# A change to a kernel

A Trainium2 kernel in raw Bass. Each change is traced through the code before it is run; then its result is given, and at the end why.

## The inputs

From the reference program:

~~~python
kernel_name = 'mk_flamingo_gated_d4_seqx_r8_5f686c'
~~~

The reference program's inputs, by name, type and shape:

~~~text
x: float32 [8, 128, 512]
ctx_4096: float32 [8, 128, 512]
mask_BxSxS2_bk0: bool [8, 128, 128]
g_xattn: float32 [4]
g_ffn: float32 [4]
L0_xattn_position_bias: float32 [32, 128, 128]
L0_xattn_ln_weight: float32 [512]
L0_xattn_w_q: float32 [4096, 512]
L0_xattn_w_k: float32 [4096, 512]
L0_xattn_w_v: float32 [4096, 512]
L0_xattn_w_out: float32 [512, 4096]
L0_ffn_W_base: float32 [512, 512]
L0_ffn_b_base: float32 [512]
L0_ffn_W_router: float32 [8, 512]
L0_ffn_A_stack: float32 [8, 16, 512]
L0_ffn_B_stack: float32 [8, 512, 16]
L1_xattn_Wq: float32 [1536, 512]
L1_xattn_Wk: float32 [384, 512]
L1_xattn_Wv: float32 [384, 512]
L1_xattn_Wo: float32 [512, 1536]
L1_ffn_W_base: float32 [512, 512]
L1_ffn_b_base: float32 [512]
L1_ffn_W_gate: float32 [8, 512]
L1_ffn_A: float32 [8, 16, 512]
L1_ffn_B: float32 [8, 512, 16]
L2_xattn_Wq: float32 [512, 512]
L2_xattn_bq: float32 [512]
L2_xattn_Wk: float32 [512, 512]
L2_xattn_bk: float32 [512]
L2_ffn_weight_q: int32 [512, 512]
L2_ffn_scale: float32 [512, 8]
L2_ffn_zp: float32 [512, 8]
L2_ffn_bias: float32 [512]
L3_xattn_Wq: float32 [512, 512]
L3_xattn_bq: float32 [512]
L3_xattn_Wk: float32 [512, 128]
L3_xattn_bk: float32 [128]
L3_xattn_Wv: float32 [512, 128]
L3_xattn_bv: float32 [128]
L3_xattn_Wo: float32 [512, 512]
L3_xattn_bo: float32 [512]
L3_ffn_w_gate: float32 [256, 512]
L3_ffn_s_wgate: float32 [256]
L3_ffn_w_up: float32 [256, 512]
L3_ffn_s_wup: float32 [256]
L3_ffn_w_down: float32 [512, 256]
L3_ffn_s_wdown: float32 [512]
L3_ffn_inv_gate: float32 [512]
L3_ffn_inv_up: float32 [512]
L3_ffn_inv_inter: float32 [256]
~~~

## The kernel

This version passes the check below. Parts that the changes do not touch are left out, as marked.

~~~python
from contextlib import ExitStack
import concourse.bass as bass
from concourse import mybir
F32 = mybir.dt.float32
F32R = mybir.dt.float32r
BF16 = mybir.dt.bfloat16
U8 = mybir.dt.uint8
U32 = mybir.dt.uint32
I32 = mybir.dt.int32
ALU = mybir.AluOpType
ACT = mybir.ActivationFunctionType
AX_X = mybir.AxisListType.X
P = 128
NB = 8
D = 512
DC = D // P
NPAIR = NB // 2
PT2 = 2 * P
EPS = 1e-5
BIG = 1e30
SUM_FLOOR = 1e-30
H0 = 32
NHP = H0 // 2
NE, RANK = 8, 16
H1, KV1, HD1 = 16, 4, 96
G1 = H1 // KV1
NCH = 3
BLK = P - HD1
# ... lines 29 to 33 left out
QMAX = 127.0
ROUND = 12582912.0
SWIGLU_LIMIT = 10.0
NGROUP = 64
L0F, L1X, L1F, L2X, L2F, L3X, L3F = range(1, 8)
UNITS = 12
PASSES = ((0, 0), (0, 1), (1, 0))
def build(nc, A, out):
    with ExitStack() as ctx:
        sems = {}
        def S(name):
            if name not in sems:
                sems[name] = ctx.enter_context(nc.semaphore(name))
            return sems[name]
        def sb(stack, name, shape, dt=F32):
            return stack.enter_context(nc.sbuf_tensor(name, shape, dt))
        banks2 = [ctx.enter_context(nc.psum_tensor(f"banks{k}", [P, 2, 512], F32)) for k in range(4)]
        def bank(n):
            return banks2[n // 2][:, n % 2, :]
        x_res = sb(ctx, "x_res", [P, NB, D])
        ident = sb(ctx, "ident", [P, P])
        iota8 = sb(ctx, "iota8", [P, NE])
        neg_half = sb(ctx, "neg_half", [P, NB])
        gates = sb(ctx, "gates", [P, 8])
        ln_w = sb(ctx, "ln_w", [P, DC])
        stat = sb(ctx, "stat", [P, NB, 6])
        mv = sb(ctx, "mv", [P, NB, 2])
        ve = sb(ctx, "ve", [P, NB])
        rstd = sb(ctx, "rstd", [P, NB])
        ctx_a = ExitStack()
        xT = [sb(ctx_a, f"xT{l}", [P, DC, NB * P], F32R) for l in range(2)]
        cT = [sb(ctx_a, f"cT{l}", [P, DC, NB * P], F32R) for l in range(2)]
# ... lines 66 to 73 left out
        madd = sb(ctx_a, "madd", [P, NB, P])
# ... lines 75 to 78 left out
        wv_ = {m: [w[:].rearrange("p (c n) -> p c n", c=DC) for w in w_part[m]] for m in "qkv"}
        wo_ = [w[:].rearrange("p (h n) -> p h n", h=2) for w in w_part["o"]]
        c_raw = kT[:].rearrange("p a h t -> p (a h) t")
        x_raw = c_raw.rearrange("p c (a d) -> p (c a) d", d=D)
        mask_raw = sA[:].rearrange("p a b k -> p (a b k)").bitcast(U8)[:, 0:NB * P].rearrange(
            "p (b k) -> p b k", b=NB)
        xr = qT[:].rearrange("p a h t -> p (a h t)").rearrange("p (b d) -> p b d", d=D)
        ms = sb(ctx_a, "ms", [P, NB])
        rr = sb(ctx_a, "rr", [P, NB])
        xw = [vA[:, 1].rearrange("p b n -> p (b n)")[:, k * D:(k + 1) * D].rearrange(
            "p (c t) -> p c t", c=DC) for k in range(2)]
        ctx_a.close()
        ctx_b = ExitStack()
        ctx_f = ExitStack()
# ... lines 93 to 103 left out
        tb = {k: sb(ctx_b, "tb_" + k, [P, D]) for k in ("f0", "f1", "f2", "x3")}
        xn = sb(ctx_b, "xn", [P, 2, D])
# ... lines 106 to 118 left out
        sm = sb(ctx_b, "sm", [P, 3, 8])
        rs = sb(ctx_b, "rs", [P, 3, 8])
        ctx_1 = ExitStack()
        wq1 = sb(ctx_1, "wq1", [P, DC, H1 * HD1])
        wk1 = sb(ctx_1, "wk1", [P, DC, KV1 * HD1])
        wv1 = sb(ctx_1, "wv1", [P, DC, KV1 * HD1])
        wo1 = sb(ctx_1, "wo1", [P, NCH * KV1, D])
        q1 = sb(ctx_1, "q1", [HD1, H1, PT2])
        at1 = sb(ctx_1, "at1", [P, NCH * KV1, PT2])
        k1 = sb(ctx_1, "k1", [HD1, KV1, 2, 2 * P])
        v1 = sb(ctx_1, "v1", [P, 2, 2, KV1 * HD1])
# ... lines 130 to 186 left out
        x_dram = A["x"].rearrange("b s d -> s b d")
        out_dram = out.rearrange("b s d -> s b d")
        def row(ap):
            return ap.rearrange("(a n) -> a n", a=1).to_broadcast([P, ap.shape[0]])
        def pairs(eng, body):
            with eng.Fori(0, NPAIR - 1) as i:
                body(i)
            body(NPAIR - 1)
        def pairs_ahead(eng, body):
            with eng.Fori(0, NPAIR - 1) as i:
                body(i, False)
            body(NPAIR - 1, True)
        block = ctx.enter_context(nc.Block())
        @block.sync
        def _(sp):
            sp.dma_start(x_res[:], x_dram).then_inc(S("x_loaded"), 16)
            sp.dma_start(c_raw, A["ctxT"]).then_inc(S("c_loaded"), 16)
            sp.dma_start(mask_raw, A["mask"].rearrange("b q k -> q b k")).then_inc(S("m_loaded"), 16)
            for k, g in enumerate(("g_xattn", "g_ffn")):
                sp.dma_start(gates[:, 4 * k:4 * k + 4], row(A[g])).then_inc(S("g_loaded"), 16)
            sp.dma_start(ln_w[:], A["ln_w"]).then_inc(S("g_loaded"), 16)
            def load_w(m, n):
                if not (isinstance(n, int) and n == 0):
                    sp.wait_ge(S(f"w{m}_lo"), n)
                sp.dma_start(w_stage[m][:], A[f"w0{m}"][n]).then_inc(S(f"w{m}_ld"), 16)
            def load_bias(n, par):
                if not (isinstance(n, int) and n < 2):
                    sp.wait_ge(S("s_added"), 4 * (n - 1))
                sp.dma_start(pbias[:, par], A["pbias"][n].rearrange("h q k -> q h k")).then_inc(S(f"pb{par}_ld"), 16)
            for m in "kvqo":
                load_w(m, 0)
            load_bias(0, 0)
            load_bias(1, 1)
            load_w("k", 1)
            load_w("q", 1)
            def step(n, par):
                load_w("v", n)
                load_w("o", n)
                load_w("q", n + 1)
                load_w("k", n + 1)
                load_bias(n + 1, 1 - par)
            with sp.Fori(0, (NHP - 2) // 2) as it:
                step(2 * it + 1, 1)
                step(2 * it + 2, 0)
            load_w("v", NHP - 1)
            load_w("o", NHP - 1)
            sp.wait_ge(S("s_done"), 4 * NHP)
            sp.dma_start(x_raw, x_dram).then_inc(S("x_again"), 16)
            sp.wait_ge(S("res"), NB)
            def load_ffn(f):
                w = ffn[f]
                sp.dma_start(w["ra"][:, :, 0:NE], A[f + "r"]).then_inc(S(f + "_ld"), 16)
                sp.dma_start(w["ra"][:, :, NE:], A[f + "a"]).then_inc(S(f + "_ld"), 16)
                sp.dma_start(w["base"][:], A[f + "base"]).then_inc(S(f + "_ld"), 16)
                sp.dma_start(w["up"][:], A[f + "up"]).then_inc(S(f + "_ld"), 16)
            def load_ctx(i):
                sp.dma_start(cTp[:], A["ctxT"][:, :, bass.ds(i * PT2, PT2)]).then_inc(S("cT_ld"), 16)
            load_ffn("f0")
            for k in ("f0", "f1", "f2", "x3"):
                sp.dma_start(tb[k][:], row(A["b_" + k])).then_inc(S("tb_ld"), 16)
            load_ctx(0)
            for t, n in ((wk1, "wk1"), (wv1, "wv1"), (wq1, "wq1"), (wo1, "wo1")):
                sp.dma_start(t[:], A[n]).then_inc(S("x1_ld"), 16)
            load_ffn("f1")
            def next_ctx(n, i):
                sp.wait_ge(S("cT_used"), n)
                load_ctx(i)
# ... lines 254 to 288 left out
        def _(pool):
# ... lines 290 to 292 left out
            pool.drain()
            pool.affine_select(out=ident[:], in_=ident[:], compare_op=ALU.not_equal, fill=1.0, base=0,
                               pattern=[[-1, P]], channel_multiplier=1).then_inc(S("const_ready"), 1)
            for c in range(DC):
                pool.wait_ge(S("c_hi"), c + 1)
                pool.tensor_tensor(cT[1][:, c, :], c_raw[:, c, :], cT[0][:, c, :].bitcast(F32),
                                   ALU.subtract).then_inc(S("c_lo"), 1)
            def split(m, n):
                pool.wait_ge(S(f"w{m}_hi"), n + 1)
                pool.tensor_tensor(w_part[m][1][:], w_stage[m][:], w_part[m][0][:].bitcast(F32),
                                   ALU.subtract).then_inc(S(f"w{m}_lo"), 1)
            split("k", 0)
            split("v", 0)
            for w, (src, dst) in enumerate(((ve, rstd), (ms, rr))):
                pool.wait_ge(S("a_var"), w + 1)
                pool.tensor_tensor(dst[:], src[:], neg_half[:], ALU.pow).then_inc(S("a_rstd"), 1)
            split("q", 0)
            split("k", 1)
            split("q", 1)
# ... lines 312 to 321 left out
            def rsqrt(n):
                pool.wait_ge(S("var_ready"), n + 1)
                pool.tensor_tensor(rstd[:, 0:2], ve[:, 0:2], neg_half[:, 0:2], ALU.pow).then_inc(S("rstd_ready"), 1)
# ... lines 325 to 330 left out
            def ffn_pool(L, t):
                def body(i):
                    add_bias(L, i, t)
                    rsqrt(NPAIR * (L - 1) + i + 1)
                pairs(pool, body)
            def plain_pool(L):
                pairs(pool, lambda i: rsqrt(NPAIR * (L - 1) + i + 1))
# ... lines 338 to 351 left out
            def f3_rsqrt(n):
                pool.wait_ge(S("f3_var"), n + 1)
                pool.tensor_tensor(rstd[:, 2:4], ve[:, 2:4], neg_half[:, 2:4], ALU.pow).then_inc(S("f3_rstd"), 1)
            def f3_smooth(n, j, w):
                pool.wait_ge(S("f3_xh"), 2 * n + j + 1)
                pool.tensor_tensor(xs[:, j, w, :], xh[:, j, :], inv3[:, w, :], ALU.mult).then_inc(S("f3_xs"), 1)
            pool.wait_ge(S("f3_ld"), 9 * 16)
            def x3_pool(i, first, last):
                for u in range(U3):
                    pool.wait_ge(S("x3_rs"), U3 * i + u + 1)
                    pool.tensor_tensor(p3[:, u % 3, 0:4], p3[:, u % 3, 0:4],
                                       rs[:, u % 3, 0:4].unsqueeze(2).to_broadcast([P, 4, P]),
                                       ALU.mult).then_inc(S("x3_p0"), 1)
                    if u == 2:
                        add_bias(L3X, i, tb["x3"])
                    if u == 3 and not first:
                        f3_rsqrt(i - 1)
                    if u == 4 and not last:
                        rsqrt(NPAIR * (L3X - 1) + i + 1)
                    if u >= G3 and not first:
                        f3_smooth(i - 1, (u - G3) // 2, u % 2)
# ... lines 373 to 379 left out
                    f3_smooth(NPAIR - 1, j, w)
        @block.scalar
        def _(act):
            act.wait_ge(S("g_loaded"), 48)
            act.activation(gates[:], gates[:], ACT.Tanh).then_inc(S("gates_ready"), 1)
            act.wait_ge(S("c_loaded"), 16)
            for c in range(DC):
                act.activation(cT[0][:, c, :], c_raw[:, c, :], ACT.Copy).then_inc(S("c_hi"), 1)
            def round_w(m, n, used, count):
                act.wait_ge(S(f"w{m}_ld"), 16 * (n + 1))
                if used:
                    act.wait_ge(S(used), count)
                act.activation(w_part[m][0][:], w_stage[m][:], ACT.Copy).then_inc(S(f"w{m}_hi"), 1)
            def store_unit(p, par, u, order):
                act.wait_ge(S("pj"), UNITS * p + order + 1)
                src = bank(order % 2)
                if u < 8:
                    t = qT if u < 4 else kT
                    h, half = (u % 4) // 2, u % 2
                    act.activation(t[:, par, h, half * 512:(half + 1) * 512], src, ACT.Copy).then_inc(S("pj_out"), 1)
                else:
                    v = u - 8
                    act.activation(vA[:, par, 2 * v:2 * v + 2, :], src.rearrange("p (b n) -> p b n", b=2),
                                   ACT.Copy).then_inc(S("pj_out"), 1)
            round_w("k", 0, None, 0)
            round_w("v", 0, None, 0)
            act.wait_ge(S("c_lo"), DC)
            for u in range(4, 8):
                store_unit(0, 0, u, u - 4)
            round_w("q", 0, None, 0)
            for u in range(8, 12):
                store_unit(0, 0, u, u - 4)
            round_w("k", 1, "pj", 4)
            act.wait_ge(S("xr_used"), NB)
            for u in range(4):
                store_unit(0, 0, u, u + 8)
# ... lines 416 to 422 left out
            def store_pT(p, g):
                act.wait_ge(S("tp"), 4 * p + g + 1)
                act.activation(pTA[:, g % 2, :], bank(4), ACT.Copy).then_inc(S("pT_ready"), 1)
# ... lines 426 to 429 left out
            def head_pair(p, par, proj, last_q):
                def unit(u):
                    if proj:
                        store_unit(p + 1, 1 - par, u, u)
                unit(0)
                exps(p, 0)
                unit(1)
                if proj:
                    round_w("v", p + 1, "pj", UNITS * p + 12)
                round_w("o", p, "o_done", NB * p + 1)
                store_pT(p, 0)
                unit(2)
                exps(p, 1)
                store_at(p, 0)
                unit(3)
                store_pT(p, 1)
                unit(4)
                exps(p, 2)
                store_at(p, 1)
                unit(5)
                if last_q:
                    round_w("q", p + 2, "pj", UNITS * (p + 1) + 4)
                store_pT(p, 2)
                unit(6)
                exps(p, 3)
                store_at(p, 2)
                unit(7)
                store_pT(p, 3)
                unit(8)
                store_at(p, 3)
                unit(9)
                if last_q:
                    round_w("k", p + 2, "pj", UNITS * (p + 1) + 8)
                unit(10)
                unit(11)
# ... lines 465 to 475 left out
                def body(i, last):
                    for j in range(2):
                        act.wait_ge(S(f + "_top"), 2 * i + j + 1)
                        act.activation(e2[:, j, :], m8[:, j, 0:1], ACT.Exp, bias=m8[:, j, 1:2], scale=-1.0)\
                           .then_inc(S(f + "_e2"), 1)
                    for j in range(2):
                        act.wait_ge(S(f + "_hst"), 2 * i + j + 1)
                        act.activation(hsT[:, j, :], bank(2 + j)[:, 256:256 + P], ACT.Copy).then_inc(S(f + "_hsT"), 1)
                    if not last:
                        store_xnT(L, i + 1)
# ... lines 486 to 607 left out
        def _(pe):
            pe.sem_inc(S("o_done"), 1)
            pe.wait_ge(S("const_ready"), 1)
            def unit(p, par, u, order):
                if not (isinstance(p, int) and p == 0 and order < 2):
                    pe.wait_ge(S("pj_out"), UNITS * p + order - 1)
                dst = bank(order % 2)
                if u < 8:
                    w, t = (wv_["q"], xT) if u < 4 else (wv_["k"], cT)
                    h, half = (u % 4) // 2, u % 2
                    n = 0
                    for c in range(DC):
                        for l, r in PASSES:
                            mm = pe.matmul(dst, w[l][:, c, h * P:(h + 1) * P], t[r][:, c, half * 512:(half + 1) * 512],
                                           start=n == 0, stop=n == 3 * DC - 1)
                            n += 1
                else:
                    for k in range(2):
                        b, n = 2 * (u - 8) + k, 0
                        for c in range(DC):
                            for l, r in PASSES:
                                mm = pe.matmul(dst[:, k * PT2:(k + 1) * PT2], cT[l][:, c, b * P:(b + 1) * P],
                                               wv_["v"][r][:, c, :], start=n == 0, stop=n == 3 * DC - 1)
                                n += 1
                mm.then_inc(S("pj"), 1)
            pe.wait_ge(S("c_lo"), DC)
            pe.wait_ge(S("wk_lo"), 1)
            for u in range(4, 8):
                unit(0, 0, u, u - 4)
            pe.wait_ge(S("wv_lo"), 1)
            for u in range(8, 12):
                unit(0, 0, u, u - 4)
            for b in range(NB):
                pe.wait_ge(S("xr_ready"), b + 1)
                if b >= 2:
                    pe.wait_ge(S("xw_ready"), b - 1)
                for c in range(DC):
                    mm = pe.transpose(bank(4 + b % 2)[:, c * P:(c + 1) * P], xr[:, b, c * P:(c + 1) * P], ident[:])
                mm.then_inc(S("xr_used"), 1)
            pe.wait_ge(S("x_split"), NB)
            pe.wait_ge(S("wq_lo"), 1)
            for u in range(4):
                unit(0, 0, u, u + 8)
            def head_pair(p, par, proj):
                def proj_unit(u):
                    if proj:
                        if u % 4 == 0:
                            pe.wait_ge(S(f"w{'qkv'[u // 4]}_lo"), p + 2)
                        unit(p + 1, 1 - par, u, u)
                def scores(g):
                    for t in range(4):
                        b = 4 * (g % 2) + t
                        mm = pe.matmul(bank(2 + g % 2)[:, t * P:(t + 1) * P], qT[:, par, g // 2, b * P:(b + 1) * P],
                                       kT[:, par, g // 2, b * P:(b + 1) * P], start=True, stop=True)
                    mm.then_inc(S("s_done"), 1)
                def turn(g):
                    pe.wait_ge(S("p_ready"), 4 * p + g + 1)
                    for t in range(4):
                        mm = pe.transpose(bank(4)[:, t * P:(t + 1) * P], sA[:, g % 2, t, :], ident[:])
                    mm.then_inc(S("tp"), 1)
                def attend(g):
                    pe.wait_ge(S("pT_ready"), 4 * p + g + 1)
                    pe.wait_ge(S("at_lo"), 4 * p + g + 1)
                    for t in range(4):
                        b = 4 * (g % 2) + t
                        mm = pe.matmul(bank(5)[:, t * P:(t + 1) * P], vA[:, par, b, (g // 2) * P:(g // 2 + 1) * P],
                                       pTA[:, g % 2, t * P:(t + 1) * P], start=True, stop=True)
                    mm.then_inc(S("pv"), 1)
                pe.wait_ge(S("pj_out"), UNITS * (p + 1))
                scores(0)
                proj_unit(0)
                proj_unit(1)
                scores(1)
                turn(0)
                proj_unit(2)
                attend(0)
                proj_unit(3)
                scores(2)
                turn(1)
                proj_unit(4)
                attend(1)
                proj_unit(5)
                scores(3)
                turn(2)
                proj_unit(6)
                attend(2)
                proj_unit(7)
                turn(3)
                proj_unit(8)
                attend(3)
                for u in range(9, 12):
                    proj_unit(u)
                pe.wait_ge(S("at_lo"), 4 * p + 5)
                pe.wait_ge(S("wo_lo"), p + 1)
                for b in range(NB):
                    pe.wait_ge(S("o_added"), NB * p + b + 1)
                    n = 0
                    for h in range(2):
                        for l, r in PASSES:
                            mm = pe.matmul(bank(6 + b % 2), atT[l][:, h, b * P:(b + 1) * P], wo_[r][:, h, :],
                                           start=n == 0, stop=n == 5)
                            n += 1
                    mm.then_inc(S("o_done"), 1)
            with pe.Fori(0, (NHP - 2) // 2) as it:
                head_pair(2 * it, 0, True)
                head_pair(2 * it + 1, 1, True)
            head_pair(NHP - 2, 0, True)
            head_pair(NHP - 1, 1, False)
            def turn_half(L, i, j):
                pe.wait_ge(S("xn_ready"), NB * (L - 1) + 2 * i + j + 1)
                for c in range(DC):
                    mm = pe.transpose(bank(j)[:, c * P:(c + 1) * P], xn[:, j, c * P:(c + 1) * P], ident[:])
                mm.then_inc(S("tr"), 1)
            def turn_xn(L, i, free=False):
                if not free:
                    pe.wait_ge(S("res"), NB * L)
                for j in range(2):
                    turn_half(L, i, j)
            def wait_xnT(L, i, j):
                pe.wait_ge(S("xnT_ready"), NB * (L - 1) + 2 * i + j + 1)
            def ffn_pe(L, f):
                w = ffn[f]
                def body(i, last):
                    for j in range(2):
                        wait_xnT(L, i, j)
                        for c in range(DC):
                            mm = pe.matmul(bank(2 + j)[:, 0:NE + P], xnT[:, c, j * P:(j + 1) * P], w["ra"][:, c, :],
                                           start=c == 0, stop=c == DC - 1)
                        mm.then_inc(S(f + "_ra"), 1)
                    for j in range(2):
                        pe.wait_ge(S("res"), NB * L + 2 * i + j - 1)
                        for c in range(DC):
                            pe.matmul(bank(4 + j), xnT[:, c, j * P:(j + 1) * P], w["base"][:, c, :],
                                      start=c == 0, stop=False)
                    for j in range(2):
                        pe.wait_ge(S(f + "_hs"), 2 * i + j + 1)
                        pe.transpose(bank(2 + j)[:, 256:256 + P], hs[:, j, :], ident[:]).then_inc(S(f + "_hst"), 1)
                    if not last:
                        turn_xn(L, i + 1, True)
                    for j in range(2):
                        pe.wait_ge(S(f + "_hsT"), 2 * i + j + 1)
                        pe.matmul(bank(4 + j), hsT[:, j, :], w["up"][:], start=False, stop=True).then_inc(S(f + "_out"), 1)
                turn_xn(L, 0)
                pe.wait_ge(S(f + "_ld"), 64)
                pairs_ahead(pe, body)
            def x1_pe(i, last):
                pe.wait_ge(S("cT_ld"), 16 * (i + 1))
                for n in range(NCH):
# ... lines 756 to 781 left out
                def scores(kv, b):
                    for h in range(G1):
                        mm = pe.matmul(bank(2 + 2 * b + h // 2)[:, (h % 2) * PT2:(h % 2 + 1) * PT2],
                                       q1[:, G1 * kv + h, b * P:(b + 1) * P], k1[:, kv, b, :], start=True, stop=True)
                    mm.then_inc(S("x1_s"), 1)
# ... lines 787 to 896 left out
                def scores(u):
                    j, g = u // G3, u % G3
                    for half in range(2):
                        pe.matmul(banks2[2 - u % 2][:, half, :], q3[:, g, j * P:(j + 1) * P],
                                  kbd[:, j, 4 * half:4 * half + 4, :], start=True, stop=True).then_inc(S("x3_s"), 1)
# ... lines 902 to 995 left out
        def _(dve):
            dve.sem_inc(S("at_lo"), 1)
            dve.sem_inc(S("o_added"), 2)
            dve.wait_ge(S("m_loaded"), 16)
            dve.tensor_scalar(madd[:], mask_raw, -1.0, BIG, ALU.add, ALU.mult)
            dve.wait_ge(S("x_loaded"), 16)
            for b in range(NB):
                dve.bn_stats(stat[:, b, :], x_res[:, b, :])
            dve.drain()
            for b in range(NB):
                dve.bn_aggr(mv[:, b, :], stat[:, b, :])
            dve.drain()
            dve.tensor_scalar(ve[:], mv[:, :, 1], EPS, None, ALU.add).then_inc(S("a_var"), 1)
            dve.wait_ge(S("a_rstd"), 1)
            for b in range(NB):
                dve.tensor_scalar(x_res[:, b, :], x_res[:, b, :], mv[:, b, 0:1], rstd[:, b:b + 1], ALU.subtract, ALU.mult)
            dve.drain()
            for b in range(NB):
                dve.tensor_tensor_reduce(out=xr[:, b, :], in0=x_res[:, b, :], in1=x_res[:, b, :], scale=1.0, scalar=0.0,
                                         op0=ALU.mult, op1=ALU.add, accum_out=rr[:, b:b + 1])
            dve.drain()
            dve.tensor_scalar(ms[:], rr[:], 1.0 / D, EPS, ALU.mult, ALU.add).then_inc(S("a_var"), 1)
            dve.wait_ge(S("a_rstd"), 2)
            for b in range(NB):
                dve.tensor_scalar(xr[:, b, :], x_res[:, b, :], rr[:, b:b + 1], None, ALU.mult).then_inc(S("xr_ready"), 1)
            dve.wait_ge(S("g_loaded"), 48)
            for b in range(NB):
                dve.wait_ge(S("xr_used"), b + 1)
                t = xw[b % 2]
                dve.tensor_tensor(t, bank(4 + b % 2).rearrange("p (c t) -> p c t", c=DC),
                                  ln_w[:].unsqueeze(2).to_broadcast([P, DC, P]), ALU.mult).then_inc(S("xw_ready"), 1)
                dve.drain()
                dve.tensor_copy(xT[0][:, :, b * P:(b + 1) * P], t)
                dve.drain()
                dve.tensor_tensor(xT[1][:, :, b * P:(b + 1) * P], t, xT[0][:, :, b * P:(b + 1) * P].bitcast(F32),
                                  ALU.subtract).then_inc(S("x_split"), 1)
            def head_pair(p, par, it):
                def scores(g):
                    s, h, hb = sA[:, g % 2], g // 2, g % 2
                    if g == 0:
                        dve.wait_ge(S(f"pb{par}_ld"), 16 * (it + 1))
                    dve.wait_ge(S("s_done"), 4 * p + g + 1)
                    dve.tensor_tensor(s, bank(2 + g % 2).rearrange("p (t k) -> p t k", t=4),
                                      pbias[:, par, h, :].unsqueeze(1).to_broadcast([P, 4, P]), ALU.add)\
                       .then_inc(S("s_added"), 1)
                    dve.drain()
                    for t in range(4):
                        e = dve.tensor_tensor_reduce(out=s[:, t, :], in0=s[:, t, :], in1=madd[:, 4 * hb + t, :], scale=-1.0,
                                                     scalar=0.1 * BIG, op0=ALU.add, op1=ALU.min,
                                                     accum_out=nmA[:, g % 2, t:t + 1])
                    e.then_inc(S("m_ready"), 1)
                def norm(g):
                    dve.wait_ge(S("e_done"), 4 * p + g + 1)
                    dve.tensor_scalar(rsA[:, g % 2], smA[:, g % 2], SUM_FLOOR, None, ALU.max)
                    dve.drain()
                    dve.reciprocal(rsA[:, g % 2], rsA[:, g % 2])
                    dve.drain()
                    for t in range(4):
                        e = dve.tensor_scalar(sA[:, g % 2, t, :], sA[:, g % 2, t, :], rsA[:, g % 2, t:t + 1], None, ALU.mult)
                    e.then_inc(S("p_ready"), 1)
                def rest(g):
                    dve.wait_ge(S("at_hi"), 4 * p + g + 1)
                    at = slice((g % 2) * 512, (g % 2 + 1) * 512)
                    dve.tensor_tensor(atT[1][:, g // 2, at], bank(5), atT[0][:, g // 2, at].bitcast(F32), ALU.subtract)\
                       .then_inc(S("at_lo"), 1)
                scores(0)
                norm(0)
                for g in range(1, 4):
                    scores(g)
                    norm(g)
                    rest(g - 1)
                rest(3)
                for b in range(NB):
                    dve.wait_ge(S("o_done"), NB * p + b + 2)
                    dve.tensor_tensor(x_res[:, b, :], bank(6 + b % 2), x_res[:, b, :], ALU.add).then_inc(S("o_added"), 1)
            with dve.Fori(0, (NHP - 2) // 2) as it:
                head_pair(2 * it, 0, it)
                head_pair(2 * it + 1, 1, it)
            head_pair(NHP - 2, 0, (NHP - 2) // 2)
            head_pair(NHP - 1, 1, (NHP - 2) // 2)
            dve.wait_ge(S("x_again"), 16)
            dve.wait_ge(S("gates_ready"), 1)
            dve.drain()
            for b in range(NB):
                dve.scalar_tensor_tensor(out=x_res[:, b, :], in0=x_res[:, b, :], scalar=gates[:, 0:1], in1=x_raw[:, b, :],
                                         op0=ALU.mult, op1=ALU.add).then_inc(S("res"), 1)
            def ln_stats(b0, k=0, done="var_ready"):
                for j in range(2):
                    dve.bn_stats(stat[:, k + j, :], x_res[:, b0 + j, :])
                dve.drain()
                for j in range(2):
                    dve.bn_aggr(mv[:, k + j, :], stat[:, k + j, :])
                dve.drain()
                dve.tensor_scalar(ve[:, k:k + 2], mv[:, k:k + 2, 1], EPS, None, ALU.add).then_inc(S(done), 1)
            def ln_apply(n, b0):
                dve.wait_ge(S("rstd_ready"), n + 1)
                if not (isinstance(n, int) and n == 0):
                    dve.wait_ge(S("tr"), 2 * n)
                for j in range(2):
                    dve.tensor_scalar(xn[:, j, :], x_res[:, b0 + j, :], mv[:, j, 0:1], rstd[:, j:j + 1],
                                      ALU.subtract, ALU.mult).then_inc(S("xn_ready"), 1)
            def next_stats(i):
                ln_stats(2 * i + 2 if not isinstance(i, int) else (2 * i + 2) % NB)
            def next_apply(L, i):
                ln_apply(NPAIR * (L - 1) + i + 1, 2 * i + 2 if not isinstance(i, int) else (2 * i + 2) % NB)
            def update(i, j, src, gate, add):
                dve.scalar_tensor_tensor(out=x_res[:, 2 * i + j, :], in0=src, scalar=gates[:, gate:gate + 1], in1=add,
                                         op0=ALU.mult, op1=ALU.add).then_inc(S("res"), 1)
            dve.drain()
            ln_stats(0)
            ln_apply(0, 0)
            dve.wait_ge(S("tb_ld"), 64)
            for k, g in (("f0", 4), ("f1", 5), ("f2", 6), ("x3", 3)):
                dve.tensor_scalar(tb[k][:], tb[k][:], gates[:, g:g + 1], None, ALU.mult)
            dve.drain().then_inc(S("tb_ready"), 1)
            def ffn_dve(L, f, gate, scaling):
                def body(i):
                    next_stats(i)
# ... lines 1114 to 1149 left out
            def recip_scale(k, n):
                dve.reciprocal(rs[:, k, 0:n], sm[:, k, 0:n])
                return dve.drain()
# ... lines 1153 to 1162 left out
                def norm(kv, b):
                    dve.wait_ge(S("x1_e"), 8 * i + 2 * kv + b + 1)
                    recip_scale(b, G1)
                    for h in range(G1):
                        e = dve.tensor_scalar(p1[:, b, h, :], p1[:, b, h, :], rs[:, b, h:h + 1], None, ALU.mult)
                    e.then_inc(S("x1_p"), 1)
# ... lines 1169 to 1229 left out
            def f3_max(i, j, w):
                dve.wait_ge(S("f3_xs"), 4 * i + 2 * j + w + 1)
                dve.tensor_reduce(am[:, j, w:w + 1], xs[:, j, w, :], AX_X, ALU.max, apply_absolute_value=True)
            def f3_scales(i):
                scales(xsc[:, i], rsc[:], am[:])
# ... lines 1235 to 1371 left out
            pairs_ahead(dve, x2_dve)
            pairs(dve, f2_dve)
            dve.wait_ge(S("x3_ld"), 7 * 16)
            dve.wait_ge(S("kmask_ready"), 1)
            dve.tensor_scalar(bq3[:], bq3[:], float(HD3) ** -0.5, None, ALU.mult).then_inc(S("bias_scaled"), 1)
            dve.wait_ge(S("f3_ld"), 9 * 16)
            dve.tensor_scalar(sd3[:], sd3[:], gates[:, 7:8], None, ALU.mult)
# ... lines 1379 to 1405 left out
def kernel(**inputs):
# ... lines 1407 to 1409 left out
    I = {k: np.asarray(v) for k, v in inputs.items()}
    def chunks(w):
        return w.reshape(-1, P, w.shape[1]).transpose(1, 0, 2)
    def columns(v):
        return v.reshape(-1, P).T
    def heads(w):
        return w.reshape(NHP, 2 * P, DC, P).transpose(0, 3, 2, 1).reshape(NHP, P, DC * 2 * P)
    def packed(w):
        w = w.reshape(-1, G1, NCH, BLK, D)
        return np.concatenate([w[:, 0:NCH].reshape(-1, NCH, HD1, D), w[:, G1 - 1]], axis=2).reshape(-1, D)
    mask = I["mask_BxSxS2_bk0"]
# ... lines 1421 to 1450 left out
    for name, a in arrays.items():
        a = np.ascontiguousarray(a)
        sent[f"in_{name}"] = a
        aps[name] = nc.dram_tensor(f"in_{name}", a.shape, mybir.dt.from_np(a.dtype), kind="ExternalInput").ap()
    out = nc.dram_tensor("out_x", (NB, P, D), F32, kind="ExternalOutput").ap()
# ... lines 1456 to 1459 left out
~~~

## The check

Each version is built for the chip and then run in the instruction-level simulator with its race detector on. The run must end, and the outputs must be finite and agree with the reference within bounds. A version can fail by a data race, a semaphore race, a deadlock, NaN or inf, wrong values, a read of memory that it has not written, or a refusal by the build. The simulator fills memory that was never written with NaN and refuses most reads of bytes that still belong to an earlier tile.

## Change 1, to the kernel above

~~~diff
--- before.py
+++ after.py
@@ -79,14 +79,14 @@
         wv_ = {m: [w[:].rearrange("p (c n) -> p c n", c=DC) for w in w_part[m]] for m in "qkv"}
         wo_ = [w[:].rearrange("p (h n) -> p h n", h=2) for w in w_part["o"]]
         c_raw = kT[:].rearrange("p a h t -> p (a h) t")
-        x_raw = c_raw.rearrange("p c (a d) -> p (c a) d", d=D)
         mask_raw = sA[:].rearrange("p a b k -> p (a b k)").bitcast(U8)[:, 0:NB * P].rearrange(
             "p (b k) -> p b k", b=NB)
         xr = qT[:].rearrange("p a h t -> p (a h t)").rearrange("p (b d) -> p b d", d=D)
+        rv = sb(ctx_a, "rv", [P, NB])
         ms = sb(ctx_a, "ms", [P, NB])
         rr = sb(ctx_a, "rr", [P, NB])
         xw = [vA[:, 1].rearrange("p b n -> p (b n)")[:, k * D:(k + 1) * D].rearrange(
-            "p (c t) -> p c t", c=DC) for k in range(2)]
+            "p (c t) -> p c t", c=DC) for k in range(4)]
         ctx_a.close()
         ctx_b = ExitStack()
         ctx_f = ExitStack()
@@ -123,6 +123,9 @@
         wk1 = sb(ctx_1, "wk1", [P, DC, KV1 * HD1])
         wv1 = sb(ctx_1, "wv1", [P, DC, KV1 * HD1])
         wo1 = sb(ctx_1, "wo1", [P, NCH * KV1, D])
+        ctx_x = ExitStack()
+        x_raw = sb(ctx_x, "x_raw", [P, NB, D])
+        ctx_x.close()
         q1 = sb(ctx_1, "q1", [HD1, H1, PT2])
         at1 = sb(ctx_1, "at1", [P, NCH * KV1, PT2])
         k1 = sb(ctx_1, "k1", [HD1, KV1, 2, 2 * P])
@@ -199,12 +202,6 @@
         block = ctx.enter_context(nc.Block())
         @block.sync
         def _(sp):
-            sp.dma_start(x_res[:], x_dram).then_inc(S("x_loaded"), 16)
-            sp.dma_start(c_raw, A["ctxT"]).then_inc(S("c_loaded"), 16)
-            sp.dma_start(mask_raw, A["mask"].rearrange("b q k -> q b k")).then_inc(S("m_loaded"), 16)
-            for k, g in enumerate(("g_xattn", "g_ffn")):
-                sp.dma_start(gates[:, 4 * k:4 * k + 4], row(A[g])).then_inc(S("g_loaded"), 16)
-            sp.dma_start(ln_w[:], A["ln_w"]).then_inc(S("g_loaded"), 16)
             def load_w(m, n):
                 if not (isinstance(n, int) and n == 0):
                     sp.wait_ge(S(f"w{m}_lo"), n)
@@ -213,10 +210,20 @@
                 if not (isinstance(n, int) and n < 2):
                     sp.wait_ge(S("s_added"), 4 * (n - 1))
                 sp.dma_start(pbias[:, par], A["pbias"][n].rearrange("h q k -> q h k")).then_inc(S(f"pb{par}_ld"), 16)
-            for m in "kvqo":
-                load_w(m, 0)
+            for c in range(DC):
+                sp.dma_start(c_raw[:, c, :], A["ctxT"][:, c, :]).then_inc(S(f"c{c}_loaded"), 16)
+            load_w("k", 0)
+            for k in range(NPAIR):
+                sp.dma_start(x_res[:, 2 * k:2 * k + 2, :], x_dram[:, 2 * k:2 * k + 2, :]).then_inc(S(f"x{k}_loaded"), 16)
+            load_w("v", 0)
+            load_w("q", 0)
+            for k, g in enumerate(("g_xattn", "g_ffn")):
+                sp.dma_start(gates[:, 4 * k:4 * k + 4], row(A[g])).then_inc(S("g_loaded"), 16)
+            sp.dma_start(ln_w[:], A["ln_w"]).then_inc(S("g_loaded"), 16)
+            sp.dma_start(mask_raw, A["mask"].rearrange("b q k -> q b k")).then_inc(S("m_loaded"), 16)
             load_bias(0, 0)
             load_bias(1, 1)
+            load_w("o", 0)
             load_w("k", 1)
             load_w("q", 1)
             def step(n, par):
@@ -230,9 +237,7 @@
                 step(2 * it + 2, 0)
             load_w("v", NHP - 1)
             load_w("o", NHP - 1)
-            sp.wait_ge(S("s_done"), 4 * NHP)
-            sp.dma_start(x_raw, x_dram).then_inc(S("x_again"), 16)
-            sp.wait_ge(S("res"), NB)
+            sp.wait_ge(S("pj"), UNITS * (NHP - 1) + 4)
             def load_ffn(f):
                 w = ffn[f]
                 sp.dma_start(w["ra"][:, :, 0:NE], A[f + "r"]).then_inc(S(f + "_ld"), 16)
@@ -245,9 +250,11 @@
             for k in ("f0", "f1", "f2", "x3"):
                 sp.dma_start(tb[k][:], row(A["b_" + k])).then_inc(S("tb_ld"), 16)
             load_ctx(0)
+            load_ffn("f1")
+            sp.wait_ge(S("pj"), UNITS * NHP)
+            sp.dma_start(x_raw[:], x_dram).then_inc(S("x_again"), 16)
             for t, n in ((wk1, "wk1"), (wv1, "wv1"), (wq1, "wq1"), (wo1, "wo1")):
                 sp.dma_start(t[:], A[n]).then_inc(S("x1_ld"), 16)
-            load_ffn("f1")
             def next_ctx(n, i):
                 sp.wait_ge(S("cT_used"), n)
                 load_ctx(i)
@@ -293,19 +300,16 @@
             pool.drain()
             pool.affine_select(out=ident[:], in_=ident[:], compare_op=ALU.not_equal, fill=1.0, base=0,
                                pattern=[[-1, P]], channel_multiplier=1).then_inc(S("const_ready"), 1)
-            for c in range(DC):
-                pool.wait_ge(S("c_hi"), c + 1)
-                pool.tensor_tensor(cT[1][:, c, :], c_raw[:, c, :], cT[0][:, c, :].bitcast(F32),
-                                   ALU.subtract).then_inc(S("c_lo"), 1)
             def split(m, n):
                 pool.wait_ge(S(f"w{m}_hi"), n + 1)
                 pool.tensor_tensor(w_part[m][1][:], w_stage[m][:], w_part[m][0][:].bitcast(F32),
                                    ALU.subtract).then_inc(S(f"w{m}_lo"), 1)
             split("k", 0)
+            pool.wait_ge(S("a_var"), 1)
+            for src, dst in ((ve, rstd), (ms, rr)):
+                e = pool.tensor_tensor(dst[:], src[:], neg_half[:], ALU.pow)
+            e.then_inc(S("a_rstd"), 1)
             split("v", 0)
-            for w, (src, dst) in enumerate(((ve, rstd), (ms, rr))):
-                pool.wait_ge(S("a_var"), w + 1)
-                pool.tensor_tensor(dst[:], src[:], neg_half[:], ALU.pow).then_inc(S("a_rstd"), 1)
             split("q", 0)
             split("k", 1)
             split("q", 1)
@@ -380,10 +384,8 @@
                     f3_smooth(NPAIR - 1, j, w)
         @block.scalar
         def _(act):
-            act.wait_ge(S("g_loaded"), 48)
-            act.activation(gates[:], gates[:], ACT.Tanh).then_inc(S("gates_ready"), 1)
-            act.wait_ge(S("c_loaded"), 16)
             for c in range(DC):
+                act.wait_ge(S(f"c{c}_loaded"), 16)
                 act.activation(cT[0][:, c, :], c_raw[:, c, :], ACT.Copy).then_inc(S("c_hi"), 1)
             def round_w(m, n, used, count):
                 act.wait_ge(S(f"w{m}_ld"), 16 * (n + 1))
@@ -402,13 +404,18 @@
                     act.activation(vA[:, par, 2 * v:2 * v + 2, :], src.rearrange("p (b n) -> p b n", b=2),
                                    ACT.Copy).then_inc(S("pj_out"), 1)
             round_w("k", 0, None, 0)
-            round_w("v", 0, None, 0)
             act.wait_ge(S("c_lo"), DC)
             for u in range(4, 8):
                 store_unit(0, 0, u, u - 4)
+            round_w("v", 0, None, 0)
             round_w("q", 0, None, 0)
             for u in range(8, 12):
+                for b in (2 * (u - 8), 2 * (u - 8) + 1):
+                    act.wait_ge(S("xw_ready"), b + 1)
+                    act.activation(xT[0][:, :, b * P:(b + 1) * P], xw[b % 4], ACT.Copy).then_inc(S("x_hi"), 1)
                 store_unit(0, 0, u, u - 4)
+            act.wait_ge(S("g_loaded"), 48)
+            act.activation(gates[:], gates[:], ACT.Tanh).then_inc(S("gates_ready"), 1)
             round_w("k", 1, "pj", 4)
             act.wait_ge(S("xr_used"), NB)
             for u in range(4):
@@ -617,6 +624,8 @@
                     h, half = (u % 4) // 2, u % 2
                     n = 0
                     for c in range(DC):
+                        if isinstance(p, int) and p == 0 and order == 0:
+                            pe.wait_ge(S("c_lo"), c + 1)
                         for l, r in PASSES:
                             mm = pe.matmul(dst, w[l][:, c, h * P:(h + 1) * P], t[r][:, c, half * 512:(half + 1) * 512],
                                            start=n == 0, stop=n == 3 * DC - 1)
@@ -630,25 +639,25 @@
                                                wv_["v"][r][:, c, :], start=n == 0, stop=n == 3 * DC - 1)
                                 n += 1
                 mm.then_inc(S("pj"), 1)
-            pe.wait_ge(S("c_lo"), DC)
             pe.wait_ge(S("wk_lo"), 1)
             for u in range(4, 8):
                 unit(0, 0, u, u - 4)
-            pe.wait_ge(S("wv_lo"), 1)
             for u in range(8, 12):
+                for b in (2 * (u - 8), 2 * (u - 8) + 1):
+                    pe.wait_ge(S("xr_ready"), b + 1)
+                    if b >= 2:
+                        pe.wait_ge(S("xw_ready"), b - 1)
+                    for c in range(DC):
+                        mm = pe.transpose(bank(4 + b % 2)[:, c * P:(c + 1) * P], xr[:, b, c * P:(c + 1) * P], ident[:])
+                    mm.then_inc(S("xr_used"), 1)
+                if u == 8:
+                    pe.wait_ge(S("wv_lo"), 1)
                 unit(0, 0, u, u - 4)
-            for b in range(NB):
-                pe.wait_ge(S("xr_ready"), b + 1)
-                if b >= 2:
-                    pe.wait_ge(S("xw_ready"), b - 1)
-                for c in range(DC):
-                    mm = pe.transpose(bank(4 + b % 2)[:, c * P:(c + 1) * P], xr[:, b, c * P:(c + 1) * P], ident[:])
-                mm.then_inc(S("xr_used"), 1)
             pe.wait_ge(S("x_split"), NB)
             pe.wait_ge(S("wq_lo"), 1)
             for u in range(4):
                 unit(0, 0, u, u + 8)
-            def head_pair(p, par, proj):
+            def head_pair(p, par, proj, last=False):
                 def proj_unit(u):
                     if proj:
                         if u % 4 == 0:
@@ -700,7 +709,10 @@
                 pe.wait_ge(S("at_lo"), 4 * p + 5)
                 pe.wait_ge(S("wo_lo"), p + 1)
                 for b in range(NB):
-                    pe.wait_ge(S("o_added"), NB * p + b + 1)
+                    if last and b >= 2:
+                        pe.wait_ge(S("res"), b - 1)
+                    else:
+                        pe.wait_ge(S("o_added"), NB * p + b + 1)
                     n = 0
                     for h in range(2):
                         for l, r in PASSES:
@@ -712,7 +724,7 @@
                 head_pair(2 * it, 0, True)
                 head_pair(2 * it + 1, 1, True)
             head_pair(NHP - 2, 0, True)
-            head_pair(NHP - 1, 1, False)
+            head_pair(NHP - 1, 1, False, True)
             def turn_half(L, i, j):
                 pe.wait_ge(S("xn_ready"), NB * (L - 1) + 2 * i + j + 1)
                 for c in range(DC):
@@ -747,7 +759,7 @@
                     for j in range(2):
                         pe.wait_ge(S(f + "_hsT"), 2 * i + j + 1)
                         pe.matmul(bank(4 + j), hsT[:, j, :], w["up"][:], start=False, stop=True).then_inc(S(f + "_out"), 1)
-                turn_xn(L, 0)
+                turn_xn(L, 0, L == L0F)
                 pe.wait_ge(S(f + "_ld"), 64)
                 pairs_ahead(pe, body)
             def x1_pe(i, last):
@@ -996,40 +1008,63 @@
         def _(dve):
             dve.sem_inc(S("at_lo"), 1)
             dve.sem_inc(S("o_added"), 2)
-            dve.wait_ge(S("m_loaded"), 16)
-            dve.tensor_scalar(madd[:], mask_raw, -1.0, BIG, ALU.add, ALU.mult)
-            dve.wait_ge(S("x_loaded"), 16)
+            for c in range(DC):
+                dve.wait_ge(S("c_hi"), c + 1)
+                dve.tensor_tensor(cT[1][:, c, :], c_raw[:, c, :], cT[0][:, c, :].bitcast(F32),
+                                  ALU.subtract).then_inc(S("c_lo"), 1)
             for b in range(NB):
+                if b % 2 == 0:
+                    dve.wait_ge(S(f"x{b // 2}_loaded"), 16)
                 dve.bn_stats(stat[:, b, :], x_res[:, b, :])
             dve.drain()
             for b in range(NB):
                 dve.bn_aggr(mv[:, b, :], stat[:, b, :])
             dve.drain()
-            dve.tensor_scalar(ve[:], mv[:, :, 1], EPS, None, ALU.add).then_inc(S("a_var"), 1)
+            dve.tensor_scalar(ve[:], mv[:, :, 1], EPS, None, ALU.add)
+            dve.drain()
+            dve.reciprocal(rv[:], ve[:])
+            dve.drain()
+            dve.tensor_tensor(ms[:], mv[:, :, 1], rv[:], ALU.mult)
+            dve.drain()
+            dve.tensor_scalar(ms[:], ms[:], EPS, None, ALU.add).then_inc(S("a_var"), 1)
             dve.wait_ge(S("a_rstd"), 1)
             for b in range(NB):
                 dve.tensor_scalar(x_res[:, b, :], x_res[:, b, :], mv[:, b, 0:1], rstd[:, b:b + 1], ALU.subtract, ALU.mult)
-            dve.drain()
-            for b in range(NB):
-                dve.tensor_tensor_reduce(out=xr[:, b, :], in0=x_res[:, b, :], in1=x_res[:, b, :], scale=1.0, scalar=0.0,
-                                         op0=ALU.mult, op1=ALU.add, accum_out=rr[:, b:b + 1])
-            dve.drain()
-            dve.tensor_scalar(ms[:], rr[:], 1.0 / D, EPS, ALU.mult, ALU.add).then_inc(S("a_var"), 1)
-            dve.wait_ge(S("a_rstd"), 2)
-            for b in range(NB):
+                dve.drain()
                 dve.tensor_scalar(xr[:, b, :], x_res[:, b, :], rr[:, b:b + 1], None, ALU.mult).then_inc(S("xr_ready"), 1)
             dve.wait_ge(S("g_loaded"), 48)
+            def x_lo(b):
+                dve.wait_ge(S("x_hi"), b + 1)
+                dve.tensor_tensor(xT[1][:, :, b * P:(b + 1) * P], xw[b % 4], xT[0][:, :, b * P:(b + 1) * P].bitcast(F32),
+                                  ALU.subtract).then_inc(S("x_split"), 1)
             for b in range(NB):
                 dve.wait_ge(S("xr_used"), b + 1)
-                t = xw[b % 2]
-                dve.tensor_tensor(t, bank(4 + b % 2).rearrange("p (c t) -> p c t", c=DC),
+                if b >= 4:
+                    dve.wait_ge(S("x_split"), b - 3)
+                dve.tensor_tensor(xw[b % 4], bank(4 + b % 2).rearrange("p (c t) -> p c t", c=DC),
                                   ln_w[:].unsqueeze(2).to_broadcast([P, DC, P]), ALU.mult).then_inc(S("xw_ready"), 1)
+                if b >= 1:
+                    x_lo(b - 1)
+            x_lo(NB - 1)
+            dve.wait_ge(S("m_loaded"), 16)
+            dve.tensor_scalar(madd[:], mask_raw, -1.0, BIG, ALU.add, ALU.mult)
+            dve.drain()
+            def ln_stats(b0, k=0, done="var_ready"):
+                for j in range(2):
+                    dve.bn_stats(stat[:, k + j, :], x_res[:, b0 + j, :])
                 dve.drain()
-                dve.tensor_copy(xT[0][:, :, b * P:(b + 1) * P], t)
+                for j in range(2):
+                    dve.bn_aggr(mv[:, k + j, :], stat[:, k + j, :])
                 dve.drain()
-                dve.tensor_tensor(xT[1][:, :, b * P:(b + 1) * P], t, xT[0][:, :, b * P:(b + 1) * P].bitcast(F32),
-                                  ALU.subtract).then_inc(S("x_split"), 1)
-            def head_pair(p, par, it):
+                dve.tensor_scalar(ve[:, k:k + 2], mv[:, k:k + 2, 1], EPS, None, ALU.add).then_inc(S(done), 1)
+            def ln_apply(n, b0):
+                dve.wait_ge(S("rstd_ready"), n + 1)
+                if not (isinstance(n, int) and n == 0):
+                    dve.wait_ge(S("tr"), 2 * n)
+                for j in range(2):
+                    dve.tensor_scalar(xn[:, j, :], x_res[:, b0 + j, :], mv[:, j, 0:1], rstd[:, j:j + 1],
+                                      ALU.subtract, ALU.mult).then_inc(S("xn_ready"), 1)
+            def head_pair(p, par, it, last=False):
                 def scores(g):
                     s, h, hb = sA[:, g % 2], g // 2, g % 2
                     if g == 0:
@@ -1064,36 +1099,40 @@
                     scores(g)
                     norm(g)
                     rest(g - 1)
-                rest(3)
-                for b in range(NB):
-                    dve.wait_ge(S("o_done"), NB * p + b + 2)
-                    dve.tensor_tensor(x_res[:, b, :], bank(6 + b % 2), x_res[:, b, :], ALU.add).then_inc(S("o_added"), 1)
+                if last:
+                    def begin_sum(b):
+                        dve.scalar_tensor_tensor(out=x_res[:, b, :], in0=x_res[:, b, :], scalar=gates[:, 0:1],
+                                                 in1=x_raw[:, b, :], op0=ALU.mult, op1=ALU.add)
+                    dve.wait_ge(S("x_again"), 16)
+                    for b in range(NB // 2):
+                        begin_sum(b)
+                    rest(3)
+                    for b in range(NB // 2, NB):
+                        begin_sum(b)
+                    dve.drain()
+                    for b in range(NB):
+                        dve.wait_ge(S("o_done"), NB * p + b + 2)
+                        dve.scalar_tensor_tensor(out=x_res[:, b, :], in0=bank(6 + b % 2), scalar=gates[:, 0:1],
+                                                 in1=x_res[:, b, :], op0=ALU.mult, op1=ALU.add).then_inc(S("res"), 1)
+                        if b == 3:
+                            ln_stats(0)
+                        if b == 5:
+                            ln_apply(0, 0)
+                else:
+                    rest(3)
+                    for b in range(NB):
+                        dve.wait_ge(S("o_done"), NB * p + b + 2)
+                        dve.tensor_tensor(x_res[:, b, :], bank(6 + b % 2), x_res[:, b, :], ALU.add).then_inc(S("o_added"), 1)
             with dve.Fori(0, (NHP - 2) // 2) as it:
                 head_pair(2 * it, 0, it)
                 head_pair(2 * it + 1, 1, it)
             head_pair(NHP - 2, 0, (NHP - 2) // 2)
-            head_pair(NHP - 1, 1, (NHP - 2) // 2)
-            dve.wait_ge(S("x_again"), 16)
             dve.wait_ge(S("gates_ready"), 1)
-            dve.drain()
-            for b in range(NB):
-                dve.scalar_tensor_tensor(out=x_res[:, b, :], in0=x_res[:, b, :], scalar=gates[:, 0:1], in1=x_raw[:, b, :],
-                                         op0=ALU.mult, op1=ALU.add).then_inc(S("res"), 1)
-            def ln_stats(b0, k=0, done="var_ready"):
-                for j in range(2):
-                    dve.bn_stats(stat[:, k + j, :], x_res[:, b0 + j, :])
-                dve.drain()
-                for j in range(2):
-                    dve.bn_aggr(mv[:, k + j, :], stat[:, k + j, :])
-                dve.drain()
-                dve.tensor_scalar(ve[:, k:k + 2], mv[:, k:k + 2, 1], EPS, None, ALU.add).then_inc(S(done), 1)
-            def ln_apply(n, b0):
-                dve.wait_ge(S("rstd_ready"), n + 1)
-                if not (isinstance(n, int) and n == 0):
-                    dve.wait_ge(S("tr"), 2 * n)
-                for j in range(2):
-                    dve.tensor_scalar(xn[:, j, :], x_res[:, b0 + j, :], mv[:, j, 0:1], rstd[:, j:j + 1],
-                                      ALU.subtract, ALU.mult).then_inc(S("xn_ready"), 1)
+            dve.wait_ge(S("tb_ld"), 64)
+            for k, g in (("f0", 4), ("f1", 5), ("f2", 6), ("x3", 3)):
+                e = dve.tensor_scalar(tb[k][:], tb[k][:], gates[:, g:g + 1], None, ALU.mult)
+            e.then_inc(S("tb_ready"), 1)
+            head_pair(NHP - 1, 1, (NHP - 2) // 2, True)
             def next_stats(i):
                 ln_stats(2 * i + 2 if not isinstance(i, int) else (2 * i + 2) % NB)
             def next_apply(L, i):
@@ -1101,13 +1140,6 @@
             def update(i, j, src, gate, add):
                 dve.scalar_tensor_tensor(out=x_res[:, 2 * i + j, :], in0=src, scalar=gates[:, gate:gate + 1], in1=add,
                                          op0=ALU.mult, op1=ALU.add).then_inc(S("res"), 1)
-            dve.drain()
-            ln_stats(0)
-            ln_apply(0, 0)
-            dve.wait_ge(S("tb_ld"), 64)
-            for k, g in (("f0", 4), ("f1", 5), ("f2", 6), ("x3", 3)):
-                dve.tensor_scalar(tb[k][:], tb[k][:], gates[:, g:g + 1], None, ALU.mult)
-            dve.drain().then_inc(S("tb_ready"), 1)
             def ffn_dve(L, f, gate, scaling):
                 def body(i):
                     next_stats(i)
~~~

### Trace

1. The hunks, in order.
 - Buffers: `x_raw` leaves the `kT` alias. `rv` [P,8] is new and `xw` grows from 2 to 4 views of `vA[:,1]`.
 - Stack `ctx_x`: `x_raw` [P,8,512] sits after `wo1`, is closed at once, and so shares bytes with `q1`.
 - SP: chunked `c{c}_loaded` and `x{k}_loaded`. The late loads move from `s_done`/`res` waits to `pj` waits, and `load_ffn("f1")` moves up.
 - Pool: loses the cT subtraction. Both `pow` ops share one `a_rstd`.
 - ACT: waits per chunk, writes `xT[0]` and increments `x_hi`. Tanh moves later.
 - PE: per-chunk `c_lo` waits, transposes interleaved with the v units, `res` waits in the last pair, and the first `turn_xn` free.
 - DVE: cT subtraction, variance formula, `x_lo`, a late mask, and a last pair that folds gate, residual and layer norm.

2. Start-up chain. Does it cycle? ACT needs `c0_loaded`..`c3_loaded` and gives `c_hi` 1..4. DVE then gives `c_lo` 1..4. ACT rounds wk before `act.wait_ge(S("c_lo"), DC)`, so Pool's `split("k", 0)` is fed. Pool then waits `a_var` 1, which DVE gives after the x loads, and SP has no wait before those. PE's unit of order 0 waits `c_lo` c+1 before chunk c, and later units follow in program order. `kT` is stored only after `c_lo` 4, when both readers of `c_raw` are done. No cycle.

3. Is the second statistic still right? The old `ms` was the mean of the squared normalised row plus EPS. The new one is var·(1/(var+EPS))+EPS, the same quantity. Each DVE step has a drain. `a_var` comes on the last op, after `ve` was drained. The increment on Pool's second `pow` waits for all eight cores (the GPSIMD page of the Trainium skill), and each core does its share of the first before the second. `a_rstd` 1 therefore covers `rstd` and `rr`.

4. The `xw` ring. `vA[:,1]` has 8·256 = 2048 floats, which is four slots of 512, so k = 3 ends exactly at 2048.
 - b=0: PE transposes to bank 4, `xr_used` 1, DVE writes slot 0, `xw_ready` 1.
 - b=1: slot 1, then `x_lo(0)` waits `x_hi` 1, which ACT gives after `xw_ready` 1.
 - b=4: slot 0 again. `x_split` ≥ 1 implies that ACT's read (through `x_hi` 1) and DVE's read are done.
 - b=7: slot 3 after `x_split` 4, then `x_lo(7)`.
 PE rewrites bank 4 at b=2 only after `xw_ready` 1.
 Could ACT and PE block each other? Order 6 needs `pj_out` 5, given by unit 8's store after `xw_ready` 2. That needs only b=0 and b=1, which are already transposed. It closes.

5. The mask now is read after `x_lo`. `sA` is first overwritten by DVE's own `scores(0)`, after `dve.drain()`. Closed.

6. The last pair, p = 15. `o_added` ends at 2+8·15 = 122. PE's b=0 and b=1 ask for 121 and 122. b=2 asks for `res` 1, given once DVE has read bank 6 at b=0. At b=3 DVE waits `o_done` 125, which needs PE's wait on `res` 2, so the writes of `x_res[0]` and `x_res[1]` are complete before `ln_stats(0)`. Algebra: gate·old + raw + gate·o equals gate·(old+o) + raw. `gates_ready` is waited on before the tb scaling and this pair. Closed.

7. The moved late loads. Formerly `sp.wait_ge(S("res"), NB)` held every load into `ctx_b` and `ctx_1` until phase A was over. Now `sp.wait_ge(S("pj"), UNITS * (NHP - 1) + 4)` = 184 holds the first group. What is dead at 184? Order 0 to 3 of pass 15 are the q units, so the readers of `xT` are done. Orders 4 to 11 still read `cT` in PE's `unit`, for k and for v.

8. Where do these loads go? `ctx_a.close()` precedes `ctx_b`, so the new stack reuses phase A's bytes. `ctx_a` starts with `xT[0]`, `xT[1]`, 16384 bytes each, so 32768 bytes; `cT` fills the next 32768. The first group, from printed shapes at four bytes:
 - one ffn set: ra 4·136·4 = 2176, base 4·512·4 = 8192, up 512·4 = 2048, so 12416; f0 and f1 make 24832;
 - `tb`: 4·2048 = 8192, total 33024;
 - `cTp`: 4·256·4 = 4096, total 37120.
 37120 exceeds 32768 by 4352, so this group cannot fit in `xT`. f0 and f1 are distinct, since both are loaded with no wait for f0's use. The declarations of `ffn` and `cTp` are left out, and the element type of four bytes there is inferred. `xn` (4096) also lies in `ctx_b`.

9. Could the excess fall on other dead bytes past `cT`? At 184 wq's stage and parts are clearly dead there, and their place is left out. The natural contiguous stack puts the excess on `cT[0]`, which PE reads for units 4 to 11 while SP's DMA writes. No wait stands between: after 184 SP issues `load_ffn("f0")`, tb, `load_ctx(0)`, f1 with none.

10. The second group, after `pj` 192: `x_raw` and the x1 weights. wq1 24576, wk1 6144, wv1 6144, wo1 24576 and `x_raw` 16384 make 77824 contiguous bytes above `ctx_b`. `ctx_b` and `ctx_f` hold at least 37120 plus `xn` 4096, so the block ends near 119040 or beyond if the ffn sets lie below. Dead at 192: `xT` and `cT` 65536, and q, k, v stages and parts 36864, 102400 in all. Par-0 halves of `qT`, `kT`, `vA` are dead too, but each is followed by its live par-1 half. So a contiguous block to 119040 would need live bytes: `qT`, `kT`, `vA` of par 1, the o weights or `atT` are still used by the last pair. `wait_ge(S("pj"), UNITS * NHP)` orders none of those reads. This is the second place where the sum does not fit.

11. Space and legality. `rv` adds 32 bytes, and the full total cannot be formed from the printed lines. `scalar_tensor_tensor` takes one PSUM input, which is legal. ACT reading SBUF and writing `xT[0]` is legal.

12. Weighing. The semaphore chains close. What remains is early DMA into reused phase A bytes: 37120 bytes released by a wait that frees 32768, then 77824 more before the last pair ends. Step 8's overlap would be met first, as unordered DMA writes against PE reads of `cT`. Exact addresses are unseen, which leaves some chance of a pass. The forecast is a data race.

Verdict before the run: it fails with a data race (chance of passing: 35 in 100).

### Result

The version failed with a data race.

~~~text
RaceCondition: Single-core race (core 0)
WRITE(tb_x3) without proper synchronization with prior op READ(cT0) which is PE instruction #4331, but this WRITE is only synchronized with PE instructions through #4320. The current op is SDMA packets on HWDGE queue of SP (qSPDynamicHW) engines 0,1,2,3,4,5,6,7,8,9,10,11,12,13,14,15 (#99 on engine 0).
Prior Instruction I-3007 :  PE Matmult out=[dt.float32@banks0_set:[[1024, 128], [1, 512]]] in=[dt.float32r@cT0_set:[[4096, 128], [1, 512]], dt.float32r@w_k1_set:[[1024, 128], [1, 128]]] start_tensor_calc=False stop_tensor_calc=False tile_size=(128, 128) tile_position=(0, 0) 
Current Instruction I-145 :  SP DMACopy out=[dt.float32@tb_x3_set:[[512, 128], [1, 512]]] in=[dt.float32@in_b_x3_set:[[0, 128], [1, 512]]] queue=qSPDynamicHW mode=Copy oob_is_err=True cce_op=AluOpType.bypass single_packet=False ant_dge_precooked=True  update:S[tb_ld]+=16
~~~

## Trying a fix

Steps 8 and 9 found this: `tb_x3` is the overflow, `cT0` the victim, PE #4331 the unordered read beyond #4320. The `tb` loads must wait for `pj` 192. Step 10's loads likely need later waits: `s_done` for `x_raw` in `kT`, `res` for the weights.

~~~diff
--- before.py
+++ after.py
@@ -80,4 +80,5 @@
         wo_ = [w[:].rearrange("p (h n) -> p h n", h=2) for w in w_part["o"]]
         c_raw = kT[:].rearrange("p a h t -> p (a h) t")
+        x_raw = c_raw.rearrange("p c (a d) -> p (c a) d", d=D)
         mask_raw = sA[:].rearrange("p a b k -> p (a b k)").bitcast(U8)[:, 0:NB * P].rearrange(
             "p (b k) -> p b k", b=NB)
@@ -124,7 +125,4 @@
         wv1 = sb(ctx_1, "wv1", [P, DC, KV1 * HD1])
         wo1 = sb(ctx_1, "wo1", [P, NCH * KV1, D])
-        ctx_x = ExitStack()
-        x_raw = sb(ctx_x, "x_raw", [P, NB, D])
-        ctx_x.close()
         q1 = sb(ctx_1, "q1", [HD1, H1, PT2])
         at1 = sb(ctx_1, "at1", [P, NCH * KV1, PT2])
@@ -248,10 +246,12 @@
                 sp.dma_start(cTp[:], A["ctxT"][:, :, bass.ds(i * PT2, PT2)]).then_inc(S("cT_ld"), 16)
             load_ffn("f0")
+            sp.wait_ge(S("pj"), UNITS * NHP)
             for k in ("f0", "f1", "f2", "x3"):
                 sp.dma_start(tb[k][:], row(A["b_" + k])).then_inc(S("tb_ld"), 16)
             load_ctx(0)
             load_ffn("f1")
-            sp.wait_ge(S("pj"), UNITS * NHP)
-            sp.dma_start(x_raw[:], x_dram).then_inc(S("x_again"), 16)
+            sp.wait_ge(S("s_done"), 4 * NHP)
+            sp.dma_start(x_raw, x_dram).then_inc(S("x_again"), 16)
+            sp.wait_ge(S("res"), NB)
             for t, n in ((wk1, "wk1"), (wv1, "wv1"), (wq1, "wq1"), (wo1, "wo1")):
                 sp.dma_start(t[:], A[n]).then_inc(S("x1_ld"), 16)
~~~

At `pj` 192 PE has finished with `xT` and `cT`, where the first group likely ends. `s_done` 64 follows the last read of `kT` and precedes DVE's wait for `x_again`, so no cycle arises; `res` 8 follows every reader of phase A. The `x_raw` alias takes no new space. The chief risk is `cTp` lying beyond `cT`, or a hidden fault in the folded last pair. A pass is more likely than not. Chance of passing: 77 in 100.

The patched version passed the check.

The patched version passed in the simulator and was not run on a chip. The patch cures the fault but orders more than needed. "The `tb` loads must wait" is too broad: if f0, f1 and `tb` lie in the order of step 8's sum, `tb_x3` is the only `tb` tile that leaves `xT`, ending 256 bytes past it, and f1 and the other three `tb` loads could stay at 184. That order rests on left-out declarations. In `kT`, `x_raw` does need its `s_done` wait; but moving it back there and holding the weights for `res` guess at left-out addresses, were not tested alone, and give up `x_raw`'s own buffer and the early weight loads.

## Why change 1 failed

The deciding rule comes from the code and the message: a DMA into reused bytes must be ordered after the last use of the old buffer on those bytes, here PE's reads. Before the change, `sp.wait_ge(S("res"), NB)` held every load into the later stacks until phase A was over. On a chip the write could land before those reads as well (not run): the architecture page of the Trainium skill says engines synchronise only through semaphores, so bias values could replace context operands of k or v.

The trace in hindsight. Steps 7 to 9 decided it, and their sums hold: 184 for the wait, 24832 and 37120 for the loads, 4352 for the excess.

Step 9's "natural contiguous stack" was a guess over left-out declarations; the message settles it for `tb_x3` on `cT0`. For `cTp` it stays likely only.

Step 10's 77824 and 119040 also hold as sums, but its second fault rested on unseen addresses. The patched version moves those loads behind `s_done` and `res`, so no run shows whether they raced.

To carry over. When a DMA into memory reused from a closed stack is moved to an earlier wait, name which old buffers that count proves dead, then place the moved loads by address: every byte must lie on those buffers or on memory that nothing still uses. A sum of sizes only shows where to look.
